# A change to a kernel

A Trainium2 kernel in Tile for eight cores. Each change is traced through the code before it is run; then its result is given, and at the end why.

## The reference

~~~python
import numpy as np
import jax
import jax.numpy as jnp
def _softmax(x, axis=-1):
    return jax.nn.softmax(x, axis=axis)
def _gelu(x):
    return jax.nn.gelu(x, approximate=True)
def _silu(x):
    return jax.nn.silu(x)
def _sigmoid(x):
    return jax.nn.sigmoid(x)
def _layernorm(x, axis=-1, eps=1e-05):
    m = jnp.mean(x, axis=axis, keepdims=True)
    v = jnp.var(x, axis=axis, keepdims=True)
    return (x - m) / jnp.sqrt(v + eps)
def _scatter_add(tgt, idx, src, axis=0):
    return tgt.at[idx].add(src)
def _segment_sum(src, seg, n):
    return jax.ops.segment_sum(src, seg, n)
kernel_name = 'mk_adj_preln_d1_adj_r2_6c73da'
def setup_float32(seed: int=0):
    np.random.seed(seed)
    _w = jnp.asarray
    def _rec_inputs():
        import jax
        import jax.numpy as jnp
        _gk = jax.random.key(0)
        x = -0.0005207 + 1.001 * jax.random.normal(jax.random.fold_in(_gk, 1), (16, 512, 128), jnp.float32)
        _a = jax.random.bernoulli(jax.random.fold_in(_gk, 2), 0.03125, (16, 512, 512))
        _a = jnp.logical_or(_a, jnp.swapaxes(_a, -1, -2))
        _a = jnp.logical_or(_a, jnp.eye(512, dtype=bool))
        _af = _a.astype(jnp.float32)
        _af = _af * jax.random.uniform(jax.random.fold_in(_gk, 3), (16, 512, 512), jnp.float32, 0.05, 1)
        adj = _af
        return (x, adj)
    x, adj = _rec_inputs()
    def _L0_gnn_setup():
        import jax, jax.numpy as jnp
        import numpy as np
        B, N, F = (8, 512, 128)
        OUT, REL = (128, 16)
        NADJ = 7
        key = jax.random.key(0)
        k0, k1, k2, k3, k4 = jax.random.split(key, 5)
        features = jax.random.normal(k0, (B, N, F), dtype=jnp.float32)
        A1 = jax.random.uniform(k1, (B, N, N), dtype=jnp.float32)
        A2 = jax.random.uniform(k2, (B, N, N), dtype=jnp.float32)
        W = jax.random.normal(k3, (NADJ, F + REL, OUT), dtype=jnp.float32) * 0.05
        W_edges = jnp.ones((NADJ, REL), dtype=jnp.float32)
        b = jax.random.uniform(k4, (N, OUT), dtype=jnp.float32, minval=-0.05, maxval=0.05)
        return {'features': features, 'A1': A1, 'A2': A2, 'W': W, 'W_edges': W_edges, 'b': b}
    _L0_gnn_all = _L0_gnn_setup()
    _L0_gnn_in = {k: v for k, v in _L0_gnn_all.items() if k in ('W', 'W_edges', 'b')}
    del _L0_gnn_all
    return {'x': x, 'adj': adj, 'L0_gnn_W': _L0_gnn_in['W'], 'L0_gnn_W_edges': _L0_gnn_in['W_edges'], 'L0_gnn_b': _L0_gnn_in['b']}
def reference_float32(x, adj, L0_gnn_W, L0_gnn_W_edges, L0_gnn_b):
    import jax
    import jax.numpy as jnp
    def _L0_gnn_ref(features, A1, A2, W, W_edges, b):
        import jax, jax.numpy as jnp
        import numpy as np
        B, N, F = (8, 512, 128)
        OUT, REL = (128, 16)
        NADJ = 7
        eye = jnp.zeros_like(A1) + jnp.eye(N, dtype=A1.dtype)
        shifted = jnp.roll(eye, 1, axis=0)
        A_fwd = [A1, A2, shifted]
        A_list = A_fwd + [jnp.swapaxes(a, 1, 2) for a in A_fwd]
        A_list.append(eye)
        A = jnp.stack(A_list, axis=0)
        HW = jnp.einsum('bnf,rfo->rbno', features, W[:, :F]) + jnp.einsum('rd,rdo->ro', W_edges, W[:, F:])[:, None, None, :]
        AHW = jnp.einsum('rbnm,rbmo->rbno', A, HW)
        out = jnp.max(AHW, axis=0) + b
        return out
    h = jnp.maximum(_layernorm(x, axis=-1), 0.0)
    x = x + _L0_gnn_ref(h, adj, adj, L0_gnn_W, L0_gnn_W_edges, L0_gnn_b)
    return x
_drawn_inputs = setup_float32
def setup_float32(seed=0):
    import zlib
    import numpy as np
    out = dict(_drawn_inputs(seed))
    spreads = {'L0_gnn_W_edges': (1.0, 0.2)}
    factors = {'L0_gnn_b': 8.0}
    for name, (base, spread) in spreads.items():
        noise = np.random.default_rng([zlib.crc32(name.encode()), seed]).standard_normal(out[name].shape)
        drawn = base * np.exp(spread * noise) if base else spread * noise
        out[name] = jnp.asarray(drawn.astype(out[name].dtype))
    for name, factor in factors.items():
        out[name] = (out[name] * factor).astype(out[name].dtype)
    return out
def setup_inputs():
    return {k: jnp.asarray(v).astype(jnp.bfloat16) for k, v in setup_float32(0).items()}
def reference(**inputs):
    out = reference_float32(**{k: v.astype(jnp.float32) for k, v in inputs.items()})
    return jax.tree.map(lambda v: v.astype(jnp.bfloat16), out)
~~~

## The kernel

This version passes the check below.

~~~python
import concourse.bass as bass
from concourse import mybir
from concourse.libnrt import (
    PhysicalAddress,
    get_dma_mask_from_physical,
    logical_to_physical_core_id,
)
F32 = mybir.dt.float32
BF = mybir.dt.bfloat16
ACT = mybir.ActivationFunctionType
ALU = mybir.AluOpType
ENG = mybir.EngineType
AX = mybir.AxisListType
CORES = ("core_b", "core_a", "hbm")
SLOT = [r & 1 | (r & 4) >> 1 | (r & 2) << 1 for r in range(8)]
ADJ = (0, 1, 3, 4)
EYE = (2, 5, 6)
def input_shard_spec():
    return {"x": (CORES, None, None), "adj": (CORES, None, None)}
def kernel(tc, ins, outs):
    nc = tc.nc
    x, adj, W, We, b = (ins[k] for k in ("x", "adj", "L0_gnn_W", "L0_gnn_W_edges", "L0_gnn_b"))
    out = outs[0]
    NB, N, F, R, T = 2, 512, 128, 7, 4
    from contextlib import ExitStack
    with ExitStack() as st:
        const = st.enter_context(tc.tile_pool(name="const", bufs=1))
        big = st.enter_context(tc.tile_pool(name="big", bufs=1))
        psM = st.enter_context(tc.tile_pool(name="psM", bufs=4, space=bass.MemoryType.PSUM))
        psO = st.enter_context(tc.tile_pool(name="psO", bufs=4, space=bass.MemoryType.PSUM))
        xs = big.tile([128, NB, T, F], BF, name="xs")
        A = [big.tile([128, T, N], BF, name=f"A{i}") for i in range(NB)]
        Wm = const.tile([128, R, 128], BF, name="Wm")
        Wr = const.tile([16, R, 128], BF, name="Wr")
        WeT = const.tile([16, R], BF, name="WeT")
        bs = const.tile([128, T, 128], BF, name="bs")
        warm = const.tile([128, 128], BF, name="warm")
        ident = const.tile([128, 128], BF, name="ident")
        ones = const.tile([128, 1], BF, name="ones")
        eps = const.tile([128, 1], F32, name="eps")
        rs = [const.tile([128, 4, 32], BF, name=f"rs{i}") for i in range(NB)]
        WeB = const.tile([16, 4, 128], BF, name="WeB")
        cz = const.tile([128, 512], BF, name="cz")
        ccol = const.tile([128, 3], F32, name="ccol")
        sts = const.tile([128, NB, T, 6], F32, name="sts")
        mv = const.tile([128, NB, T, 2], F32, name="mv")
        std = const.tile([128, NB, T], F32, name="std")
        rstd = const.tile([128, NB, T], F32, name="rstd")
        nmr = const.tile([128, NB, T], F32, name="nmr")
        xb = big.tile([128, NB, T, F], BF, name="xb")
        h = [big.tile([128, T, F], BF, name=f"h{i}") for i in range(NB)]
        hT = [big.tile([128, N], BF, name=f"hT{i}") for i in range(NB)]
        AT = [big.tile([128, T, T, 128], BF, name="AT0"), big.tile([128, T, N], BF, name="AT1")]
        xo = big.tile([128, T, F], BF, name="xo")
        G1 = [big.tile([128, N], BF, name=f"G1{i}") for i in range(NB)]
        G2 = [big.tile([128, T, 128], BF, name=f"G2{i}") for i in range(NB)]
        rsT = [big.tile([128, 128], BF, name=f"rsT{i}") for i in range(NB)]
        er = [[big.tile([128, N], BF, name=f"er{i}{k}") for k in range(3)] for i in range(NB)]
        em = [[big.tile([128, N], BF, name=f"em{i}{k}") for k in range(2)] for i in range(NB)]
        ae = [big.tile([128, 4, 4, 128], BF, name=f"ae{i}") for i in range(NB)]
        ah = [big.tile([128, 2, 2, 128], BF, name=f"ah{i}") for i in range(NB)]
        hy = [big.tile([128, T, F], BF, name=f"hy{i}") for i in range(NB)]
        PIECES = [(i, q, 2) for i in range(NB) for q in (0, 2)]
        am = [big.tile([128, 2, F], BF, name=f"am{k}") for k in range(4)]
        om = [big.tile([128, 2, F], BF, name=f"om{k}") for k in range(4)]
        gath = [big.tile([128, 8, 2, F], BF, name=f"gath{k}") for k in range(4)]
        mine = [g[:, 0] for g in gath]
        cp = big.tile([128, 3, N], BF, name="cp")
        acc = const.tile([128, NB, 3], F32, name="acc")
        sp = [big.tile([128, 2, N], BF, name=f"sp{i}") for i in range(NB)]
        with tc.manual_schedule(engines={ENG.PE, ENG.DVE, ENG.Activation, ENG.Pool, ENG.SP}), ExitStack() as st2:
            def ld_x(eng, i):
                eng.dma_start(xs[:, i], x[i].rearrange(("(p t) f -> p t f", "(t p) f -> p t f")[i], t=T))
            def ld_a(eng, i, q):
                eng.dma_start(A[i][:, 2 * q : 2 * q + 2, :], adj[i].rearrange("(t p) m -> p t m", t=T)[:, 2 * q : 2 * q + 2, :])
            ld_x(nc.sync, 0)
            for t in range(T):
                nc.sync.dma_start(A[0][:, t, :], adj[0].rearrange("(p t) m -> p t m", t=T)[:, t, :])
            ld_x(nc.sync, 1)
            with nc.allow_non_contiguous_dma(reason="tiny"):
                nc.sync.dma_start(WeT[:], We.rearrange("r d -> d r"))
            nc.sync.dma_start(Wr[:], W[:, F : F + 16, :].rearrange("r d o -> d r o"))
            nc.sync.dma_start(Wm[:], W[:, 0:F, :].rearrange("r f o -> f r o"))
            nc.sync.dma_start_transpose(AT[1][:], adj[1])
            ld_a(nc.sync, 1, 0)
            ld_a(nc.sync, 1, 1)
            nc.sync.dma_start(bs[:], b.rearrange("(p t) o -> p t o", t=T))
            nc.sync.dma_start(xo[:], x[1].rearrange("(p t) f -> p t f", t=T))
            nc.vector.memset(warm[:], 0.0)
            nc.vector.memset(eps[:], 1e-5)
            nc.gpsimd.memset(ident[:], 0.0)
            nc.gpsimd.affine_select(
                out=ident[:], in_=ident[:], compare_op=ALU.not_equal, fill=1.0, base=0,
                pattern=[[-1, 128]], channel_multiplier=1,
            )
            nc.gpsimd.memset(ones[:], 1.0)
            nc.gpsimd.memset(WeB[:], 0.0)
            for i in range(NB):
                nc.gpsimd.memset(rs[i][:], 0.0)
            def mtile(shape, dt, name):
                return psM.tile(shape, dt, name=name, tag="m")
            pw = mtile([128, N], F32, "pw")
            for _ in range(6):
                nc.tensor.matmul(
                    pw[:].rearrange("p (a c) -> p a c", a=4), lhsT=warm[:],
                    rhs=warm[:].unsqueeze(1).to_broadcast([128, 4, 128]), start=True, stop=True,
                )
            def bn(i, ts):
                for t in ts:
                    nc.vector.bn_stats(sts[:, i, t, :], xs[:, i, t, :])
            def aggr(i, ts):
                for t in ts:
                    nc.vector.bn_aggr(mv[:, i, t, :], sts[:, i, t, :])
            def sqrt(i, a, c):
                nc.scalar.activation(std[:, i, a:c], mv[:, i, a:c, 1], ACT.Sqrt, bias=eps[:], scale=1.0)
            def recip(i, a, c):
                nc.vector.reciprocal(rstd[:, i, a:c], std[:, i, a:c])
            def shift(i, a, c):
                nc.vector.scalar_tensor_tensor(nmr[:, i, a:c], mv[:, i, a:c, 0], -1.0, rstd[:, i, a:c], op0=ALU.mult, op1=ALU.mult)
            def norm(i, ts):
                for t in ts:
                    nc.scalar.activation(h[i][:, t, :], xs[:, i, t, :], ACT.Relu, bias=nmr[:, i, t : t + 1], scale=rstd[:, i, t : t + 1])
            P, H = {}, {}
            def at_pe(i, q):
                pt = psO.tile([128, T, 2, 128], BF, name="pt", tag="o")
                P["at", i, q] = pt
                for t in range(2):
                    for t1 in range(T):
                        nc.tensor.transpose(pt[:, t1, t, :], A[i][:, 2 * q + t, t1::4], ident[:])
            def at_ev(i, q):
                (nc.scalar.copy if (i, q) == (0, 0) else nc.vector.tensor_copy)(AT[i][:, :, 2 * q : 2 * q + 2, :], P["at", i, q][:])
            def rs2_pe(i):
                pr = P["rs", i]
                for t1 in range(T):
                    for k in range(2):
                        nc.tensor.matmul(pr[:, 1, t1 : t1 + 1], lhsT=sp[i][:, k, t1::4], rhs=ones[:], start=k == 0, stop=k == 1)
            def asum(i):
                nc.gpsimd.tensor_tensor(sp[i][:, 0:2], A[i][:, 0:2, :], A[i][:, 2:4, :], op=ALU.add)
            def rs1_dve(i, ts):
                for t in ts:
                    nc.vector.tensor_scalar(cp[:, t], A[i][:, t, :], 1.0, 0.0, op0=ALU.mult, op1=ALU.add, accum_out=acc[:, i, t : t + 1])
            def rs1_pe(i):
                P["rs", i] = pr = psO.tile([128, 2, 4], F32, name="pr", tag="o")
                for t in range(1 - i, T):
                    for t1 in range(T):
                        nc.tensor.matmul(pr[:, 0, t : t + 1], lhsT=AT[i][:, t1, t::4] if i else AT[i][:, t1, t, :], rhs=ones[:], start=(t1 == 0), stop=(t1 == T - 1))
            def rs_ev(i):
                a = 1 - i
                nc.vector.tensor_copy(
                    rs[i][:, :, a:8], P["rs", i][:].rearrange("p d t -> p (d t)")[:, a:8].unsqueeze(1).to_broadcast([128, 4, 8 - a])
                )
            def rst_pe(i):
                P["rt", i] = pq = psO.tile([128, 128], BF, name="pq", tag="o")
                nc.tensor.transpose(pq[:], rs[i][:].rearrange("p g d -> p (g d)"), ident[:])
            def rst_ev(i):
                (nc.vector.tensor_copy, nc.scalar.copy)[i](rsT[i][:], P["rt", i][:])
            def ht_pe(i):
                P["ht", i] = ph = mtile([128, N], BF, "ph")
                for t in (0, 1, 3, 2):
                    nc.tensor.transpose(ph[:, t * 128 : (t + 1) * 128], h[i][:, t, :], ident[:])
            def ht_ev(i):
                (nc.scalar.copy, nc.vector.tensor_copy)[i](hT[i][:], P["ht", i][:])
            def g2_pe(i, ts=range(T)):
                if 0 in ts:
                    P["g2", i] = mtile([128, N], F32, "pg2")
                pg = P["g2", i]
                for t in ts:
                    nc.tensor.matmul(pg[:], lhsT=h[i][:, t, :], rhs=A[i][:, t, :], start=(t == 0), stop=(t == T - 1))
            def g1_pe(i, a=0, c=T):
                P["g1", i, a] = pg = mtile([128, N], F32, "pg1")
                for t in range(T):
                    v = AT[i][:, t].rearrange("j (p t) -> j t p", t=T) if i else AT[i][:, t]
                    nc.tensor.matmul(
                        pg[:, 0 : 128 * (c - a)].rearrange("f (t p) -> f t p", p=128), lhsT=h[i][:, t, :], rhs=v[:, a:c],
                        start=(t == 0), stop=(t == T - 1),
                    )
            def g2_ev(i):
                nc.scalar.copy(G2[i][:], P["g2", i][:].rearrange("f (p t) -> f t p", t=T))
            def g1_ev(i, a=0, c=T, b=0):
                nc.scalar.copy(G1[i][:, 128 * a : 128 * c], P["g1", i, b][:, 128 * (a - b) : 128 * (c - b)])
            def eye_pe(i, k):
                P["e", i, k] = po = mtile([128, N], F32, "pe")
                nc.tensor.matmul(po[:], lhsT=Wm[:, EYE[k], :], rhs=hT[i][:], start=True, stop=True)
            def eye_ev(i, k):
                nc.scalar.activation(er[i][k][:], P["e", i, k][:], ACT.Identity, bias=ccol[:, k : k + 1], scale=1.0)
            def eye_max(i):
                nc.vector.tensor_tensor(em[i][0][:], er[i][0][:], er[i][1][:], op=ALU.max)
            def eye_last(i):
                nc.vector.tensor_tensor(em[i][1][:], em[i][0][:], er[i][2][:], op=ALU.max)
            def em_pe(i, ts=range(T)):
                if i == 0:
                    pf = psO.tile([128, T, 128], BF, name="pf", tag="o")
                else:
                    pf = mtile([128, T, 128], BF, "pf")
                for t in ts:
                    P["em", i, t // 2] = pf
                    nc.tensor.transpose(pf[:, t, :], em[i][1][:, t::4] if i else em[i][1][:, t * 128 : (t + 1) * 128], ident[:])
            def bias(i):
                def mm(t, po, c, first):
                    nc.tensor.matmul(
                        po.rearrange("p r o -> p (r o)"), lhsT=rsT[i][32 * t : 32 * t + 32, :],
                        rhs=cz[32 * t : 32 * t + 32, 128 * c : 128 * (c + po.shape[1])], start=first, stop=not first,
                    )
                for t in range(T):
                    P["o", i, t] = psO.tile([128, 4, 128], F32, name="po", tag="o")
                    H[i, t] = P["o", i, t][:, 0:2], P["o", i, t][:, 2:4]
                    if (i, t) == (0, 0):
                        adj_pe(0, 0)
                if i == 1:
                    P["o", 1, "x"] = px = mtile([128, 2, 128], F32, "px")
                    H[1, 1] = px[:], H[1, 1][1]
                for t in range(T):
                    if (i, t) == (1, 1):
                        mm(1, H[1, 1][1], 2, True)
                    else:
                        mm(t, P["o", i, t][:], 0, (i, t) != (0, 0))
                if i == 1:
                    mm(1, H[1, 1][0], 0, True)
            def adj_pe(i, t, part=(1, 0)):
                first = (i, t) == (0, 0)
                for h in part:
                    lhsT, r = ((G1[i][:, t * 128 : (t + 1) * 128], 0), (G2[i][:, t, :], 3))[h]
                    nc.tensor.matmul(
                        H[i, t][h].rearrange("p r o -> p (r o)"), lhsT=lhsT, rhs=Wm[:, r : r + 2, :].rearrange("f r o -> f (r o)"),
                        start=first and h == 1, stop=(h == 0 or (i, t) == (1, 1)) and not first,
                    )
            def half_ev(i, t):
                nc.scalar.copy(ae[i][:, t, 2:4], H[i, t][1])
            def half_max(i, t):
                nc.vector.tensor_tensor(ah[i][:, t % 2], H[i, t][0], ae[i][:, t, 2:4], op=ALU.max)
            def adj_red(i, t):
                nc.vector.tensor_reduce(am[2 * i + t // 2][:, t % 2, :], P["o", i, t][:].rearrange("p r o -> p o r"), axis=AX.X, op=ALU.max)
            def adj_ev(i, t):
                nc.scalar.copy(ae[i][:, t], P["o", i, t][:])
            def adj_max1(i, t, step):
                if step == 0:
                    nc.vector.tensor_tensor(ah[i][:, t % 2], ae[i][:, t, 0:2, :], ae[i][:, t, 2:4, :], op=ALU.max)
                else:
                    nc.vector.tensor_tensor(am[2 * i + t // 2][:, t % 2, :], ah[i][:, t % 2, 0, :], ah[i][:, t % 2, 1, :], op=ALU.max)
            def fin_max(k, a=0, c=2):
                i, t0, n = PIECES[k]
                nc.vector.tensor_tensor(om[k][:, a:c], P["em", i, t0 // 2][:, t0 + a : t0 + c, :], am[k][:, a:c], op=ALU.max)
            def fin_add(k, a=0, c=2):
                i, t0, n = PIECES[k]
                nc.vector.tensor_tensor(mine[k][:, a:c], om[k][:, a:c], xb[:, i, t0 + a : t0 + c, :], op=ALU.add)
            def hy_norm(i, ts):
                for t in ts:
                    nc.vector.tensor_scalar(hy[i][:, t, :], xs[:, i, t, :], mv[:, i, t, 0:1], rstd[:, i, t : t + 1], op0=ALU.subtract, op1=ALU.mult)
            def hy_relu(i, a, c):
                nc.vector.tensor_scalar(h[i][:, a:c, :], hy[i][:, a:c, :], 0.0, None, op0=ALU.max)
            bn(0, (0, 1))
            aggr(0, (0, 1))
            sqrt(0, 0, 2)
            bn(0, (2, 3))
            recip(0, 0, 2)
            aggr(0, (2, 3))
            sqrt(0, 2, 4)
            hy_norm(0, (0, 1))
            recip(0, 2, 4)
            hy_relu(0, 0, 2)
            shift(0, 2, 4)
            hy_norm(0, (3,))
            norm(0, (2,))
            at_pe(0, 0)
            hy_relu(0, 3, 4)
            at_ev(0, 0)
            at_pe(0, 1)
            at_ev(0, 1)
            for g, r in enumerate(ADJ):
                nc.gpsimd.tensor_copy(WeB[:, g, 4 * (g // 2) :: 33], WeT[:, r : r + 1].to_broadcast([16, 4]))
            asum(0)
            ow = out.rearrange("(c i) (p t) o -> c i p t o", i=NB, t=T)
            cc = st2.enter_context(
                tc.collective(
                    replica_groups=[list(range(8))], shared_outs=[g[:, 1:] for g in gath], sems=2 * len(PIECES)
                )
            )
            asum(1)
            nc.gpsimd.tensor_tensor(xb[:, 1], xo[:], bs[:], op=ALU.add)
            g2_pe(0, (0, 1))
            pc = psO.tile([128, 3], F32, name="pc", tag="o")
            for k, r in enumerate(EYE):
                nc.tensor.matmul(pc[:, k : k + 1], lhsT=Wr[:, r, :], rhs=WeT[:, r : r + 1], start=True, stop=True)
            pz = psO.tile([128, 512], F32, name="pz", tag="o")
            for g, r in enumerate(ADJ):
                nc.tensor.matmul(pz[:, g * 128 : (g + 1) * 128], lhsT=WeB[:, g, :], rhs=Wr[:, r, :], start=True, stop=True)
            nc.scalar.copy(cz[:], pz[:])
            ht_pe(0)
            ht_ev(0)
            g2_pe(0, (2, 3))
            bn(1, range(T))
            aggr(1, range(T))
            rs1_dve(0, (0,))
            nc.vector.tensor_copy(ccol[:], pc[:])
            sqrt(1, 0, 4)
            g2_ev(0)
            recip(1, 0, 4)
            g1_pe(0)
            g1_ev(0)
            hy_norm(1, range(T))
            nc.vector.tensor_copy(rs[0][:, :, 0:1], acc[:, 0, 0:1].unsqueeze(1).to_broadcast([128, 4, 1]))
            rs1_pe(0)
            rs2_pe(0)
            rs_ev(0)
            hy_relu(1, 0, 4)
            for k in range(3):
                eye_pe(0, k)
                eye_ev(0, k)
            rst_pe(0)
            rst_ev(0)
            ht_pe(1)
            ht_ev(1)
            bias(0)
            adj_pe(0, 1)
            adj_pe(0, 2)
            adj_pe(0, 3)
            eye_max(0)
            nc.vector.tensor_tensor(xb[:, 0], xs[:, 0], bs[:], op=ALU.add)
            adj_red(0, 0)
            eye_pe(1, 0)
            adj_red(0, 1)
            adj_ev(0, 3)
            eye_ev(1, 0)
            eye_last(0)
            for k in (1, 2):
                eye_pe(1, k)
                eye_ev(1, k)
            rs1_pe(1)
            rs2_pe(1)
            g2_pe(1, (0,))
            em_pe(0)
            g2_pe(1, (1,))
            adj_red(0, 2)
            rs_ev(1)
            adj_max1(0, 3, 0)
            for t in range(2):
                fin_max(0, t, t + 1)
            adj_max1(0, 3, 1)
            for t in range(2):
                fin_add(0, t, t + 1)
            g2_pe(1, (2,))
            rst_pe(1)
            g2_pe(1, (3,))
            rst_ev(1)
            g2_ev(1)
            for t in range(2):
                fin_max(1, t, t + 1)
            eye_max(1)
            for t in range(2):
                fin_add(1, t, t + 1)
            eye_last(1)
            g1_pe(1, 0, 2)
            g1_ev(1, 0, 1)
            g1_ev(1, 1, 2)
            bias(1)
            adj_pe(1, 0)
            adj_pe(1, 1)
            half_ev(1, 1)
            em_pe(1, (0, 1))
            g1_pe(1, 2, 4)
            em_pe(1, (2, 3))
            g1_ev(1, 2, 3, 2)
            g1_ev(1, 3, 4, 2)
            for h in (1, 0):
                for t in (2, 3):
                    adj_pe(1, t, (h,))
            adj_ev(1, 2)
            adj_red(1, 0)
            half_max(1, 1)
            fin_max(2, 0, 1)
            adj_max1(1, 1, 1)
            fin_add(2, 0, 1)
            fin_max(2, 1, 2)
            fin_add(2, 1, 2)
            adj_red(1, 3)
            adj_max1(1, 2, 0)
            fin_max(3, 1, 2)
            adj_max1(1, 2, 1)
            fin_add(3, 1, 2)
            fin_max(3, 0, 1)
            fin_add(3, 0, 1)
            def sends(k, q):
                if k == 2 and SLOT[q] == 1:
                    return [slice(0, 2)]
                return [slice(t, t + 1) for t in ((1, 0) if k == 3 else (0, 1))]
            for arm in tc.SwitchCoreId([ENG.Pool, ENG.SP], n=512):
                rank = arm.logical % 8
                base = arm.logical - rank
                node = arm.node_id_4
                phys = [logical_to_physical_core_id(base + q, node, trn_type="TRN2") for q in range(8)]
                dst = PhysicalAddress.from_phys(phys[0], node_id=node)
                masks = [get_dma_mask_from_physical(p, phys[0]) for p in phys]
                bits = [bin(m).count("1") for m in masks]
                if rank == 0:
                    cc.wait_entry_barrier(synchronizes=[g[:, 1:] for g in gath])
                    order = [(k, a, c) for k in range(4) for a, c in ((0, 1), (1, 4), (4, 8))]
                    order.insert(1, order.pop(3))
                    for k, a, c in order:
                        i, t0, n = PIECES[k]
                        if c > 1:
                            cc.wait_inc(
                                cc.sems[2 * k + a // 4], sum(bits[q] * len(sends(k, q)) for q in range(1, 8) if a <= SLOT[q] < c),
                                acquire=[gath[k][:, max(a, 1) : c]],
                            )
                        nc.sync.dma_start(
                            ow[a:c, i, :, t0 : t0 + n].rearrange("c p t o -> p c t o"), gath[k][:, a:c],
                        )
                else:
                    for k, (i, t0, n) in enumerate(PIECES):
                        for t in sends(k, rank):
                            cc.remote_dma(
                                gath[k][:, SLOT[rank], t], mine[k][:, t], remote_sem=cc.sems[2 * k + SLOT[rank] // 4],
                                pid=dst.pnc, routing_id=dst.rid, dma_engine_mask=masks[rank],
                            )
~~~

## The check

Each version is built for the chip and then run in the instruction-level simulator with its race detector on. The run must end, and the outputs must be finite and agree with the reference within bounds. A version can fail by a data race, a semaphore race, a deadlock, NaN or inf, wrong values, a read of memory that it has not written, or a refusal by the build. The simulator fills memory that was never written with NaN and refuses most reads of bytes that still belong to an earlier tile. Tile gives a tile its slot at its first write; tiles of one tag take their slots in the order in which the code first writes them, while other ready work may be reordered; a deadlock over slots is found when the kernel is built.

## Change 1, to the kernel above

~~~diff
--- before.py
+++ after.py
@@ -71,20 +71,17 @@
         with tc.manual_schedule(engines={ENG.PE, ENG.DVE, ENG.Activation, ENG.Pool, ENG.SP}), ExitStack() as st2:
             def ld_x(eng, i):
                 eng.dma_start(xs[:, i], x[i].rearrange(("(p t) f -> p t f", "(t p) f -> p t f")[i], t=T))
-            def ld_a(eng, i, q):
-                eng.dma_start(A[i][:, 2 * q : 2 * q + 2, :], adj[i].rearrange("(t p) m -> p t m", t=T)[:, 2 * q : 2 * q + 2, :])
             ld_x(nc.sync, 0)
-            for t in range(T):
-                nc.sync.dma_start(A[0][:, t, :], adj[0].rearrange("(p t) m -> p t m", t=T)[:, t, :])
+            for q in (slice(0, 1), slice(1, 2), slice(2, 4)):
+                nc.sync.dma_start(A[0][:, q, :], adj[0].rearrange("(p t) m -> p t m", t=T)[:, q, :])
             ld_x(nc.sync, 1)
             with nc.allow_non_contiguous_dma(reason="tiny"):
                 nc.sync.dma_start(WeT[:], We.rearrange("r d -> d r"))
             nc.sync.dma_start(Wr[:], W[:, F : F + 16, :].rearrange("r d o -> d r o"))
+            nc.sync.dma_start(bs[:], b.rearrange("(p t) o -> p t o", t=T))
             nc.sync.dma_start(Wm[:], W[:, 0:F, :].rearrange("r f o -> f r o"))
             nc.sync.dma_start_transpose(AT[1][:], adj[1])
-            ld_a(nc.sync, 1, 0)
-            ld_a(nc.sync, 1, 1)
-            nc.sync.dma_start(bs[:], b.rearrange("(p t) o -> p t o", t=T))
+            nc.sync.dma_start(A[1][:], adj[1].rearrange("(t p) m -> p t m", t=T))
             nc.sync.dma_start(xo[:], x[1].rearrange("(p t) f -> p t f", t=T))
             nc.vector.memset(warm[:], 0.0)
             nc.vector.memset(eps[:], 1e-5)
@@ -206,6 +203,7 @@
                     H[i, t] = P["o", i, t][:, 0:2], P["o", i, t][:, 2:4]
                     if (i, t) == (0, 0):
                         adj_pe(0, 0)
+                        ht_pe(1)
                 if i == 1:
                     P["o", 1, "x"] = px = mtile([128, 2, 128], F32, "px")
                     H[1, 1] = px[:], H[1, 1][1]
@@ -276,7 +274,6 @@
                 )
             )
             asum(1)
-            nc.gpsimd.tensor_tensor(xb[:, 1], xo[:], bs[:], op=ALU.add)
             g2_pe(0, (0, 1))
             pc = psO.tile([128, 3], F32, name="pc", tag="o")
             for k, r in enumerate(EYE):
@@ -297,57 +294,56 @@
             recip(1, 0, 4)
             g1_pe(0)
             g1_ev(0)
-            hy_norm(1, range(T))
+            hy_norm(1, (0, 1, 2))
             nc.vector.tensor_copy(rs[0][:, :, 0:1], acc[:, 0, 0:1].unsqueeze(1).to_broadcast([128, 4, 1]))
             rs1_pe(0)
             rs2_pe(0)
             rs_ev(0)
+            hy_norm(1, (3,))
             hy_relu(1, 0, 4)
             for k in range(3):
                 eye_pe(0, k)
                 eye_ev(0, k)
             rst_pe(0)
             rst_ev(0)
-            ht_pe(1)
+            bias(0)
             ht_ev(1)
-            bias(0)
-            adj_pe(0, 1)
-            adj_pe(0, 2)
-            adj_pe(0, 3)
-            eye_max(0)
-            nc.vector.tensor_tensor(xb[:, 0], xs[:, 0], bs[:], op=ALU.add)
-            adj_red(0, 0)
-            eye_pe(1, 0)
-            adj_red(0, 1)
+            for t in (1, 2, 3):
+                adj_pe(0, t)
+            adj_ev(0, 2)
             adj_ev(0, 3)
-            eye_ev(1, 0)
-            eye_last(0)
-            for k in (1, 2):
+            for k in range(3):
                 eye_pe(1, k)
                 eye_ev(1, k)
+            eye_max(0)
+            adj_red(0, 0)
+            eye_last(0)
+            adj_red(0, 1)
+            nc.vector.tensor_tensor(xb[:, 0], xs[:, 0], bs[:], op=ALU.add)
+            adj_max1(0, 3, 0)
+            em_pe(0)
             rs1_pe(1)
+            g2_pe(1, (0,))
             rs2_pe(1)
-            g2_pe(1, (0,))
-            em_pe(0)
-            g2_pe(1, (1,))
-            adj_red(0, 2)
-            rs_ev(1)
-            adj_max1(0, 3, 0)
+            g2_pe(1, (1, 2))
             for t in range(2):
                 fin_max(0, t, t + 1)
             adj_max1(0, 3, 1)
             for t in range(2):
                 fin_add(0, t, t + 1)
-            g2_pe(1, (2,))
+            adj_max1(0, 2, 0)
+            rs_ev(1)
             rst_pe(1)
             g2_pe(1, (3,))
             rst_ev(1)
             g2_ev(1)
-            for t in range(2):
-                fin_max(1, t, t + 1)
+            fin_max(1, 1, 2)
+            adj_max1(0, 2, 1)
+            fin_add(1, 1, 2)
+            fin_max(1, 0, 1)
             eye_max(1)
-            for t in range(2):
-                fin_add(1, t, t + 1)
+            fin_add(1, 0, 1)
+            nc.vector.tensor_tensor(xb[:, 1], xo[:], bs[:], op=ALU.add)
             eye_last(1)
             g1_pe(1, 0, 2)
             g1_ev(1, 0, 1)
@@ -382,7 +378,7 @@
             def sends(k, q):
                 if k == 2 and SLOT[q] == 1:
                     return [slice(0, 2)]
-                return [slice(t, t + 1) for t in ((1, 0) if k == 3 else (0, 1))]
+                return [slice(t, t + 1) for t in ((1, 0) if k in (1, 3) else (0, 1))]
             for arm in tc.SwitchCoreId([ENG.Pool, ENG.SP], n=512):
                 rank = arm.logical % 8
                 base = arm.logical - rank
~~~

### Trace

1. Hunks in the diff's order.
 - Loads: `ld_a` goes; `A[0]` arrives in slices 0:1, 1:2, 2:4; `A[1]` arrives in one DMA; the `bs` load moves ahead of `Wm`.
 - `bias`: at (0,0) `ht_pe(1)` follows `adj_pe(0, 0)` (tag "m", tile `ph`).
 - The Pool add into `xb[:, 1]` is removed.
 - `hy_norm(1)` is split into (0,1,2) and, after `rs_ev(0)`, (3,).
 - `ht_pe(1)` leaves its old place; `ht_ev(1)` follows `bias(0)`.
 - Batch 0: `adj_ev(0, 2)` with two `adj_max1(0, 2, ·)` replaces `adj_red(0, 2)`; `em_pe(0)` now precedes `rs1_pe(1)`; `rs2_pe(1)` sits inside batch 1's g2 group; piece 1 finishes t=1 first.
 - `xb[:, 1]` is written on Vector after `fin_add(1, 0, 1)`.
 - `sends`: k=1 uses order (1, 0).

2. Loads. `adj[0].rearrange("(p t) m -> p t m", t=T)[:, 2:4, :]` is [128, 2, 512], matching `A[0][:, 2:4, :]`. The slices cover t = 0, 1, 2, 3 once each. `A[1][:]` is [128, 4, 512], matching `"(t p) m -> p t m"`, the mapping `ld_a` used. No call to `ld_a` remains in the changed text or in the untouched stretches. The transpose into `AT[1]` is still the only one, and the Trainium skill says a transpose beside ordinary DMAs needs no ordering. Coverage is complete.

3. `ht_pe(1)` inside `bias`. Does the name `h` still denote the tile list? `adj_pe` binds its own local `h` in `for h in part`, and the kernel-level `for h in (1, 0)` comes after every later use of the list. At `bias(0)` it is the list. The reads are `h[1][:, t, :]`, written by `hy_relu(1, 0, 4)`, which comes before `bias(0)` and after `hy_norm(1, (3,))`. All four t of `hy[1]` precede that relu.

4. Does the transpose disturb the open group of `po(0,0)`? `adj_pe(0, 0)` issues h=1 with start=True on columns 256–511, then h=0 with start=False on columns 0–255, both without stop; `mm(0, ..., 0, False)` adds the bias and stops. `ph` is a different live PSUM tile, hence another bank. A 2-byte transpose clears bits only in its own bank, by the Trainium skill's PSUM page, so the bits of `po(0,0)` remain and the bias accumulates.

5. Tag "m", four slots. First writes up to pg2(1): pw 0, pg2(0) 1, ph(0) 2, pg1(0) 3, pe 4, 5, 6, ph(1) 7, pe(1) 8, 9, 10, pg2(1) 11. `ph(1)` needs the slot of pg1(0), freed by `g1_ev(0)` on Scalar, which precedes every `eye_ev`. pe(1,0) needs pe(0,0), freed by `eye_ev(0, 0)`. pg2(1) needs ph(1), freed by `ht_ev(1)` on Vector, on which `eye_pe(1, 0)` already depends through `hT[1]`. None of these releases lies behind its own waiter.

6. Tag "o". First writes: pt 0, pt 1, pc 2, pz 3, pr(0) 4, pq(0) 5, po 6–9, pf(0) 10, pr(1) 11, pq(1) 12, po(1) 13–16. pf now comes ahead of pr(1). po(0,0) is released by `adj_red(0, 0)`; the em transposes also need `eye_last(0)`, next on Vector. po(0,1) is released by `adj_red(0, 1)`, po(0,2) now by `adj_ev(0, 2)`, po(0,3) by `adj_ev(0, 3)`, pf by its last reader `fin_max(1, 0, 1)`, pr(1) by `rs_ev(1)`, pq(1) by `rst_ev(1)`.

7. Can the waits for these releases form a cycle? Vector runs `rst_ev(0)`, `ht_ev(1)`, `eye_max(0)`, `adj_red(0, 0)`, `eye_last(0)`, `adj_red(0, 1)`, xb0, `adj_max1(0, 3, 0)`, then the `fin_max(0)` pair. TensorE runs rst, adj(0,0), ht(1), bias matmuls, adj 1–3, eye(1), em(0), rs1(1). Everything Vector needs up to `adj_red(0, 1)` lies before em(0) in TensorE's order. `adj_max1(0, 3, 0)` needs Scalar's `adj_ev(0, 3)`, which precedes `eye_ev(1, ·)` and needs only adj 3. `rs_ev(1)` needs rs1 and rs2 of batch 1; both lie before `rst_pe(1)`, which is what waits on `rs_ev(1)`. `fin_max(1, 0, 1)` needs nothing of `bias(1)`. The graph closes without a loop.

8. `rs2_pe(1)` between `g2_pe(1, (0,))` and (1, 2). pr(1) and pg2(1) are distinct tiles of distinct pools, so the start flags of rs2 clear bits in another bank. Within pr, rs1's columns finish before rs2 begins, and clearing bits leaves their data.

9. Piece 0 and 1 values. `adj_max1(0, 3, ·)` uses `ah[0][:, 1]` and writes `am[1][:, 1]`; `adj_max1(0, 2, ·)` uses `ah[0][:, 0]` and writes `am[1][:, 0]`, reading `ae[0][:, 2]`, filled by `adj_ev(0, 2)`. `fin_max(1, 1, 2)` reads `am[1][:, 1]`, written several instructions earlier. `fin_max(1, 0, 1)` follows `adj_max1(0, 2, 1)`. `fin_add(1, 0, 1)` follows its max. Rounding to bf16 before or after a max gives the same result, as rounding is monotone.

10. `xb`. Is `xb[:, 1]` ready for `fin_add(2, 0, 1)`? The Vector add stands before `eye_last(1)`, and the piece 2 adds come much later. Its inputs `xo` and `bs` are SBUF tiles filled by DMA, a legal tensor_tensor with both starting at partition 0. `xb[:, 0]` still precedes `fin_add(0, ...)`. No Pool instruction is left needing the removed result.

11. `sends`. For k=1 the list still has two slices for every q, so `len(sends(k, q))` and the `wait_inc` totals are unchanged; k=2 slot 1 keeps its single slice. Each slice writes its own `gath[1][:, SLOT, t]`, and rank 0 waits for the whole total before storing either t. The order (1, 0) matches `fin_add(1, 1, 2)` running before `fin_add(1, 0, 1)`.

12. Weighing. No fault was found on any schedule traced. The riskiest new access is `ht_pe(1)` placed inside the open group of `po(0,0)`; separate banks and `g1_ev(0)`'s earlier release close it. Next comes the swap of pf and pr(1), closed by `adj_red(0, 0)` and `adj_red(0, 1)` preceding their need. The forecast is a pass.

Verdict before the run: it passes the check (chance of passing: 92 in 100).

### Result

The version passed the check.

## Why change 1 passed

A near version produced NaN or inf:

~~~text
concourse.bass_interp.WorkerFailure: Worker process crashed during simulation: 1 (exit code 1), 2 (exit code 1), 3 (exit code 1), 4 (exit code 1), 5 (exit code 1), 6 (exit code 1), 7 (exit code 1), 8 (exit code 1)
Worker 1 raised bass_rust.NonfiniteError: pf_365 has 16384 nan elements, 100%
(The other workers' errors are in this exception's `raised`, and on stderr.)
~~~

From that version to this one:

~~~diff
--- before.py
+++ after.py
@@ -316,13 +316,4 @@
                 eye_pe(1, k)
                 eye_ev(1, k)
-            em_pe(0)
-            rs1_pe(1)
-            g2_pe(1, (0,))
-            rs2_pe(1)
-            g2_pe(1, (1, 2))
-            rst_pe(1)
-            g2_pe(1, (3,))
-            rst_ev(1)
-            g2_ev(1)
             eye_max(0)
             adj_red(0, 0)
@@ -331,4 +322,9 @@
             nc.vector.tensor_tensor(xb[:, 0], xs[:, 0], bs[:], op=ALU.add)
             adj_max1(0, 3, 0)
+            em_pe(0)
+            rs1_pe(1)
+            g2_pe(1, (0,))
+            rs2_pe(1)
+            g2_pe(1, (1, 2))
             for t in range(2):
                 fin_max(0, t, t + 1)
@@ -338,4 +334,8 @@
             adj_max1(0, 2, 0)
             rs_ev(1)
+            rst_pe(1)
+            g2_pe(1, (3,))
+            rst_ev(1)
+            g2_ev(1)
             fin_max(1, 1, 2)
             adj_max1(0, 2, 1)
~~~

The easiest place to break is the regrouped end of batch 0. `em_pe(0)` transposes slices of `em[0][1]`, and only `eye_last(0)` writes that tile, as the max of `em[0][0]` and `er[0][2]`. In the passing version `em_pe(0)` stands after `eye_last(0)` and `adj_max1(0, 3, 0)`, so TensorE's read has an earlier write to depend on.

The near version had `em_pe(0)` straight after the `eye_pe(1, k)` and `eye_ev(1, k)` loop, ahead of `eye_max(0)`; the differing lines move it down. Dependencies come from accesses in the order the code writes them, so there the transpose saw no earlier writer of `em[0][1]` and could read it unwritten. The differing lines also move `rst_pe(1)` behind `rs_ev(1)`; in the near version that transpose would read only the zeros that the memset left in `rs[1]`, a second fault, but a finite one that cannot give this message. The message fits: `pf_365 has 16384 nan elements, 100%`. One transpose writes 128 × 128 = 16384 elements, and `em_pe(0)` makes its output under the name `pf`. That these are the output of its first transpose is likely, since `fin_max(0, 0, 1)` is the first to read `pf` and reads that slice; the message names `pf` but not the slice.

The deciding rule, that a read must follow its write in the code, comes from the code with the check's NaN fill; the message confirms it. The kernel before the change had the same protection: `eye_last(0)` preceded `em_pe(0)`.

On a chip. No chip run of this version is shown, and a pass in the simulator leaves that open.

The trace in hindsight. The forecast was right. Step 6 came closest to deciding it: "the em transposes also need `eye_last(0)`, next on Vector". That is the true dependency, and the line order makes it hold, but it served there as a point about slots; step 12 ranked `ht_pe(1)` and the swap of pf and pr(1) as the riskiest places instead. The slot numbers recount correctly: tag "m" 0–11 up to pg2(1), tag "o" 0–16 with pf 10 and pr(1) 11.



The pass settles, for the simulator, the doubts about the open group in `po(0,0)`, the slot cycle and the `sends` order. No step rested on left-out lines.

To carry over. When a block of TensorE work is moved among Vector steps in Tile, check for each transpose that its source's only writer (here `eye_last(0)` for `em[0][1]`) still stands earlier in the code, because a later writer gives the read nothing to wait for.
